# A change to a kernel

A Trainium2 kernel in raw Bass. Each change is traced through the code before it is run; then its result is given, and at the end why.

## The inputs

From the reference program:

~~~python
kernel_name = 'mk_early_fusion_embed_d1_tok_img512_r4_80a040'
~~~

The reference program's inputs, by name, type and shape:

~~~text
x: float32 [4, 128, 50, 3]
x_txt: int32 [4, 512]
L0_tok_W0: float32 [3, 64]
L0_tok_as0: float32 [4, 16]
L0_tok_ad0: float32 [4, 16]
L0_tok_bg0: float32 [64]
L0_tok_R0: float32 [3, 64]
L0_tok_g0: float32 [64]
L0_tok_b0: float32 [64]
L0_tok_W1: float32 [64, 128]
L0_tok_as1: float32 [4, 32]
L0_tok_ad1: float32 [4, 32]
L0_tok_bg1: float32 [128]
L0_tok_R1: float32 [64, 128]
L0_tok_g1: float32 [128]
L0_tok_b1: float32 [128]
L0_tok_W2: float32 [128, 64]
L0_tok_as2: float32 [4, 16]
L0_tok_ad2: float32 [4, 16]
L0_tok_bg2: float32 [64]
L0_tok_R2: float32 [128, 64]
L0_tok_g2: float32 [64]
L0_tok_b2: float32 [64]
L0_tok_fpW: float32 [3200, 128]
L0_tok_fpb: float32 [128]
L0_tok_fng: float32 [128]
L0_tok_fnb: float32 [128]
L0_tok_edge_index: int32 [2, 148]
L0_txt_conv_w: float32 [128, 8000, 3]
L0_attn_in_proj_w: float32 [4, 128, 512]
L0_attn_conv_w: float32 [4, 256, 1, 4]
L0_attn_conv_b: float32 [4, 256]
L0_attn_x_proj_w: float32 [4, 256, 128]
L0_attn_dt_w: float32 [4, 256, 256]
L0_attn_dt_b: float32 [4, 256]
L0_attn_A_log: float32 [4, 256, 64]
L0_attn_D_param: float32 [4, 256]
L0_attn_out_w: float32 [4, 256, 128]
L0_attn_ln_g: float32 [4, 128]
L0_attn_ln_b: float32 [4, 128]
L0_ffn_pos_w: float32 [128, 1, 3]
L0_ffn_pos_b: float32 [128]
L0_ffn_qkv_w: float32 [384, 128]
L0_ffn_qkv_b: float32 [384]
L0_ffn_wo_w: float32 [128, 128]
L0_ffn_wo_b: float32 [128]
~~~

## The kernel

This version passes the check below. Parts that the changes do not touch are left out, as marked.

~~~python
from contextlib import ExitStack
import numpy as np
import concourse.bass as bass
from concourse import mybir
F32 = mybir.dt.float32
BF16 = mybir.dt.bfloat16
I32 = mybir.dt.int32
ALU = mybir.AluOpType
ACT = mybir.ActivationFunctionType
AX = mybir.AxisListType
P = 128
EPS = 1e-5
B, S = 4, 640
TILES = S // P
def embed_stage(nc, T, shared):
    h_tok, x_tok, ident = shared["h_tok"], shared["x_tok"], shared["ident"]
    DM = h_tok.shape[2]
    J = T["xT"].shape[2]
    NE = T["edges"].shape[1]
    H = 4
    CIN = [T["W"][l].shape[0] for l in range(3)]
    COUT = [T["W"][l].shape[1] for l in range(3)]
# ... lines 23 to 42 left out
    with ExitStack() as ctx:
        def sb(name, shape, dt=F32):
            return ctx.enter_context(nc.sbuf_tensor("g_" + name, shape, dt))
        def ps(name, shape):
            return ctx.enter_context(nc.psum_tensor("g_" + name, shape, F32))
        def sem(name):
            return ctx.enter_context(nc.semaphore("g_" + name))
        ids = sb("ids", [P, 3, NT], I32)
        after = sb("after", [P, NT, DM])
# ... lines 52 to 58 left out
        def at(home, first, *shape):
            size = int(np.prod(shape))
            names = "abc"[:len(shape)]
            part = home[:, first:first + size]
# ... lines 63 to 162 left out
        def field(eng, reg, regs, e, first, bits, size):
# ... lines 164 to 169 left out
            return nc.s_assert_within(eng.snap(reg, min_val=0, max_val=(1 << bits) - 1), 0, J - 1,
                                      skip_runtime_bounds_check_because="the numbers are clamped to J - 1 before they are packed")
# ... lines 172 to 211 left out
        with nc.Block() as block:
            @block.sync
            def _(sp):
# ... lines 215 to 228 left out
                for pb in range(PB):
                    if pb:
                        sp.wait_ge(nrm_ready, (pb * 3 - 1) * NG)
                    for k in range(2):
                        for c in range(3):
                            sp.dma_start(x0C[CH * c:CH * c + CH, :, k, :],
                                         T["xT"][c, pb * 2:pb * 2 + 2, CAT[k]:CAT[k] + CH, :].rearrange("b j p -> j b p")
# ... lines 236 to 239 left out
            def _(pool):
# ... lines 241 to 245 left out
                pool.memset(x_tok[:], 0.0).then_inc(cleared, 1)
# ... lines 247 to 249 left out
                for k, dst in ((1, h_tok), (0, x_tok), (2, after)):
# ... lines 251 to 260 left out
                for pb in range(PB):
                    for l in range(3):
                        lp = pb * 3 + l
                        C = COUT[l] // H
# ... lines 265 to 270 left out
                        for e in range(NE):
# ... lines 272 to 274 left out
                            ins = pool.tensor_tensor(
                                slots[:, e % SLOTS[l]].rearrange("p b (h c) -> p b h c", c=C),
                                hb[l][:, :, bass.ds(j, 1), :].rearrange("p b o (h c) -> p b (o h) c", c=C),
                                E[:, :, :, e:e + 1].to_broadcast([P, 2, H, C]),
# ... lines 279 to 282 left out
            def _(act):
# ... lines 284 to 288 left out
                def blocks():
                    for j in range(CH):
                        act.activation(block0[:, j, :], wc[0][:], ACT.Copy, scale=mask[:, j:j + 1]).then_inc(block_ready, 1)
                blocks()
                act.wait_ge(loaded, N_REST * 16)
                for pb in range(PB):
                    for l in range(4):
                        n = COUT[min(l, 2)]
                        def stage(G):
# ... lines 298 to 303 left out
                            act.activation(xTs[:, G % XR, 0:w], TB[G % 2][:, 0:w], ACT.Gelu,
                                           scale=gcol[:, l - 1:l], bias=bcol[:, l - 1:l]).then_inc(xT_ready, 1)
                        def take(G):
# ... lines 307 to 309 left out
                            act.copy(hb[l][:, G // GR, G % GR * 2:G % GR * 2 + 2, :], banks(l, G)[:, :, 0:n]
# ... lines 311 to 315 left out
                        act.preload_act_table_set("natural_log_exp_and_others")
                        for bb in range(2):
                            act.wait_ge(sm_pe, lp * N_SP + 1 + bb)
                            act.copy(esT[0:2 * J, bb, :], TB[bb][0:2 * J, :]).then_inc(sm_act, 1)
                        for bb in range(2):
                            act.wait_ge(sm_pe, lp * N_SP + 3 + bb)
                            act.activation(M2[:, bb].rearrange("p (a n) -> p a n", a=2), PJ[:, 2 * bb:2 * bb + 2, 0:2 * NE],
                                           ACT.Copy, scale=0.2).then_inc(sm_act, 1)
# ... lines 324 to 326 left out
                        for bb in range(2):
                            act.wait_ge(sm_dve, lp * N_SM + 15 + bb)
                            act.activation(F2[:, bb], M2[:, bb], ACT.Ln).then_inc(sm_act, 1)
# ... lines 330 to 342 left out
            def _(pe):
# ... lines 344 to 349 left out
                for pb in range(PB):
                    for l in range(4):
# ... lines 352 to 357 left out
                        def turn(G):
# ... lines 359 to 363 left out
                            if COUT[l - 1] == P:
                                for a in range(2):
                                    ins = pe.transpose(TB[G % 2][:, a * P:(a + 1) * P], nrm[:, G % NR, a * P:(a + 1) * P], ident[:])
                            else:
                                ins = pe.transpose(TB[G % 2][:, 0:P], nrm[:, G % NR, 0:P], ident[:])
# ... lines 369 to 405 left out
                        for bb in range(2):
                            for hd in range(H):
                                ins = pe.transpose(TB[bb][0:2 * J, hd * P:(hd + 1) * P], esd[:, bb, hd, :], ident[:])
# ... lines 409 to 417 left out
            def _(v):
# ... lines 419 to 449 left out
                chain(v.tensor_tensor(mask[:], ident[0:CROW, 0:CH], ident[0:CROW, CH:2 * CH], ALU.add))
                chain(v.tensor_tensor(mask[:], mask[:], ident[0:CROW, 2 * CH:3 * CH], ALU.add))
# ... lines 452 to 495 left out
                for pb in range(PB):
                    for l in range(4):
# ... lines 498 to 562 left out
                        if l == 1:
                            C = n // H
                            v.wait_ge(sm_act, lp * N_SA + N_SA)
                            def product(e):
                                j = source_of_four(v, here, dst, e)
                                ins = v.tensor_tensor(
                                    slots[:, e % SLOTS[l]].rearrange("p b (h c) -> p b h c", c=C),
                                    hb[l][:, :, bass.ds(j, 1), :].rearrange("p b o (h c) -> p b (o h) c", c=C),
                                    E[:, :, :, e:e + 1].to_broadcast([P, 2, H, C]), ALU.mult)
# ... lines 572 to 613 left out
                xB = x_tok[:].rearrange("p (b j) c -> p b j c", b=B)
# ... lines 615 to 634 left out
                xw = xB[:, :, 1:TILES, :].rearrange("p b j c -> p b (j c)")
                link(v.tensor_tensor(hw, xw, hw, ALU.add))
# ... lines 637 to 646 left out
                for t in range(B * TILES):
                    ins = v.tensor_scalar(x_tok[:, t, :], h_tok[:, t, :], mv2[:, t, 0:1], rs2[:, t:t + 1],
                                          ALU.subtract, ALU.mult)
                link(ins)
def mamba_stage(nc, T, shared):
    x_tok, ident = shared["x_tok"], shared["ident"]
    LAYERS, DM = T["in_w"].shape[0], T["in_w"].shape[1]
    DT = T["in_w"].shape[2] // 2 // P
    NST = T["A_log"].shape[2]
    W = DT * S
    KC = T["cwr"].shape[1]
    PAD = KC - 1
# ... lines 659 to 663 left out
    NLB = LAYERS * B
    UNITS = NLB * NST
    LAST = LAYERS - 1
    OUT, TR, ZP, CV, GZ, GX, BCP, DTP, SP, UP = 1, 6, 9, 13, 21, 25, 29, 32, 40, 44
    N_TR, N_ZP, N_CV, N_BCP, N_DTP, NQ = 3, 4, 8, 3, 6, 4
    ABS, EXPA, STORE = 38, 39, 45
    STATS, RSTD, STEP, SCALE_R, NORM, SCALE, SHIFT = 48, 49, 50, 51, 52, 58, 59
    QW = W // NQ
    THIRDS = ((0, 224), (224, 448), (448, S))
    with ExitStack() as ctx:
        def sb(name, shape, dt=F32):
            return ctx.enter_context(nc.sbuf_tensor("m_" + name, shape, dt))
        def sem(name):
            return ctx.enter_context(nc.semaphore("m_" + name))
        inw = sb("inw", [P, LAYERS, 2 * DT * P])
        convw = sb("convw", [P, LAYERS, KC, DT * P])
        xw = sb("xw", [P, LAYERS, DT, 2 * NST])
        dtw = sb("dtw", [P, LAYERS, DT, DT * P])
        outw = sb("outw", [P, LAYERS, DT, DM])
        convb = sb("convb", [P, LAYERS, DT])
        dtb = sb("dtb", [P, LAYERS, DT])
        dvec = sb("dvec", [P, LAYERS, DT])
        A = sb("A", [P, LAYERS, DT, NST])
        gcol = sb("gcol", [P, LAYERS])
        bcol = sb("bcol", [P, LAYERS])
        grow = sb("grow", [P, DM])
        brow = sb("brow", [P, DM])
        diagD = sb("diagD", [P, LAYERS, DT, P])
        eps = sb("eps", [P, 1])
        threehalf = sb("threehalf", [P, 1])
        xT = sb("xT", [P, 2, PAD + S])
        sz = sb("sz", [P, 2, W])
        xc = sb("xc", [P, W])
        soft = sb("soft", [P, W])
        dt_ = sb("dt", [P, 2, DT, S])
        u = sb("u", [P, 2, DT, S])
        yz = sb("yz", [P, W])
        zdt = yz
        CB = sb("CB", [P, S])
        BC = sb("BC", [P, UB, 2 * S])
        hs = sb("hs", [P, RH, DT, S])
        cwrow = hs[:].rearrange("p r d t -> p (r d t)")[:, 0:LAYERS * KC * DT * P].rearrange(
            "p (l q n) -> p l q n", l=LAYERS, q=KC)
# ... lines 707 to 715 left out
        nmr = sb("nmr", [P, TILES])
        PS = ctx.enter_context(nc.psum_tensor("m_PS", [P, 4096], F32))
        Y = PS[:, 0:W]
        C = PS[:, 1536:2048]
        half = [PS[:, 2048:2048 + S], PS[:, 3072:3072 + S]]
        scr = nc.dram_tensor("m_scr", (2, NST, 2 * S), F32, kind="Internal").ap()
        w_loaded = [sem(f"w_loaded{l}") for l in range(LAYERS)]
        a_exp, a_ready, diag_ready, padded = sem("a_exp"), sem("a_ready"), sem("diag_ready"), sem("padded")
        convw_ready, eps_ready, halved = sem("convw_ready"), sem("eps_ready"), sem("halved")
        tr_ready, tr_taken, z_ready, z_taken = sem("tr_ready"), sem("tr_taken"), sem("z_ready"), sem("z_taken")
        cv_ready, cv_taken, sz_ready, xc_ready = sem("cv_ready"), sem("cv_taken"), sem("sz_ready"), sem("xc_ready")
        bcp_ready, bcp_taken, dtp_ready, dtp_taken = sem("bcp_ready"), sem("bcp_taken"), sem("dtp_ready"), sem("dtp_taken")
        out_ready, out_taken = sem("out_ready"), sem("out_taken")
        bc_stored = sem("bc_stored")
        tanhz_ready, tanhx_ready, ln_ready, dt_copied = sem("tanhz_ready"), sem("tanhx_ready"), sem("ln_ready"), sem("dt_copied")
        abs_ready, expabs_ready = sem("abs_ready"), sem("expabs_ready")
        dt_ready, u_ready = sem("dt_ready"), sem("u_ready")
        bc_loaded = [sem(f"bc_loaded{k}") for k in range(UB)]
        w_ready, da_ready, scan_done = sem("w_ready"), sem("da_ready"), sem("scan_done")
        c_ready, prod_ready, tail_ready, sum_done = sem("c_ready"), sem("prod_ready"), sem("tail_ready"), sem("sum_done")
        yz_ready, skip_done = sem("yz_ready"), sem("skip_done")
        ln_step = sem("ln_step")
        x_ready, scaled, shifted = sem("x_ready"), sem("scaled"), sem("shifted")
        NW = 12
        def at(g):
# ... lines 741 to 746 stand in the diff
                e = min(b, (a // 512 + 1) * 512)
                out.append((a, e))
                a = e
            return out
        with nc.Block() as block:
            @block.sync
            def _(sp):
                for l in range(LAYERS):
                    for dst, src in (
                        (cwrow[:, l], T["cwr"][l:l + 1].to_broadcast([P, KC, DT * P])),
                        (inw[:, l], T["in_w"][l]),
                        (xw[:, l, :, 0:NST], T["xw"][l, :, NST:2 * NST].rearrange("(a k) n -> k a n", k=P)),
                        (xw[:, l, :, NST:], T["xw"][l, :, 0:NST].rearrange("(a k) n -> k a n", k=P)),
                        (dtw[:, l], T["dw"][l].rearrange("(a k) n -> k a n", k=P)),
                        (outw[:, l], T["ow"][l].rearrange("(a k) n -> k a n", k=P)),
                        (convb[:, l], T["cb"][l]),
                        (dtb[:, l], T["db"][l]),
                        (dvec[:, l], T["D"][l]),
                        (A[:, l], T["A_log"][l].rearrange("(a k) n -> k a n", k=P)),
                        (gcol[:, l:l + 1], T["ln_g"][l].unsqueeze(1)),
                        (bcol[:, l:l + 1], T["ln_b"][l].unsqueeze(1)),
                    ):
                        sp.dma_start(dst, src).then_inc(w_loaded[l], 16)
                sp.dma_start(grow[:], T["ln_g"][LAST:LAST + 1, :].to_broadcast([P, DM])).then_inc(w_loaded[LAST], 16)
                sp.dma_start(brow[:], T["ln_b"][LAST:LAST + 1, :].to_broadcast([P, DM])).then_inc(w_loaded[LAST], 16)
                def store(q):
                    sp.wait_ge(bcp_taken, (q + 1) * N_BCP)
                    sp.dma_start(scr[q % 2, :, 0:S], CB[NST:2 * NST, :]).then_inc(bc_stored, 16)
                    sp.dma_start(scr[q % 2, :, S:2 * S], CB[0:NST, :]).then_inc(bc_stored, 16)
# ... lines 776 to 788 left out
            def _(pool):
                pool.memset(xT[:, :, 0:PAD], 0.0).then_inc(padded, 1)
                pool.memset(eps[:], EPS).then_inc(eps_ready, 1)
                pool.memset(threehalf[:], 1.5).then_inc(eps_ready, 1)
                for l in range(LAYERS):
                    pool.wait_ge(w_loaded[l], (NW + (2 if l == LAST else 0)) * 16)
                    pool.tensor_tensor(convw[:, l], cwrow[:, l],
                                       inw[:, l, 0:DT * P].unsqueeze(1).to_broadcast([P, KC, DT * P]), ALU.mult
                                       ).then_inc(convw_ready, 1)
                pool.wait_ge(convw_ready, LAYERS)
                def w_unit(g):
                    p, n = at(g)
                    if n == 0:
                        pool.wait_ge(u_ready, (p + 1) * NQ)
                    pool.wait_ge(bc_loaded[g % UB], (g // UB + 1) * 16)
                    if g >= RH:
                        pool.wait_ge(prod_ready, g - RH + 1)
                        pool.wait_ge(tail_ready, g - RH + 1)
                    pool.tensor_tensor(hs[:, g % RH], u[:, p % 2], BC[:, g % UB:g % UB + 1, 0:S].to_broadcast([P, DT, S]),
                                       ALU.mult).then_inc(w_ready, 1)
                def tail_unit(g):
                    pool.wait_ge(scan_done, 2 * g + 2)
                    if g >= RP:
                        pool.wait_ge(sum_done, g - RP + 1)
                    pool.tensor_tensor(pr[:, g % RP, :].rearrange("p (d t) -> p d t", d=DT)[:, :, XD:S],
                                       hs[:, g % RH, :, XD:S],
                                       BC[:, g % UB:g % UB + 1, S + XD:2 * S].to_broadcast([P, DT, XP]), ALU.mult
                                       ).then_inc(tail_ready, 1)
                for g in range(AHEAD):
                    w_unit(g)
                for g in range(UNITS):
                    if g + AHEAD < UNITS:
                        w_unit(g + AHEAD)
# ... lines 822 to 833 stand in the diff
                    ins.then_inc(ln_step, 1)
                    done[0] += 1
                def linked():
                    act.wait_ge(ln_step, done[0])
                def copy_c(g, taken=None):
                    p, n = at(g)
                    act.wait_ge(bc_loaded[g % UB], (g // UB + 1) * 16)
                    if g >= 1:
                        act.wait_ge(prod_ready, g)
                    if taken:
                        act.wait_ge(*taken)
                    act.copy(C[:, 0:XD], BC[:, g % UB, S:S + XD]).then_inc(c_ready, 1)
                def decay(g):
                    p, n = at(g)
                    l, b = place(p)
                    def one(d):
                        if n == 0 and d == 0:
                            act.wait_ge(dt_ready, (p + 1) * NQ)
                        if g >= 1:
                            act.wait_ge(scan_done, 2 * (g - 1) + d + 1)
                        act.activation(half[d], dt_[:, p % 2, d], ACT.Exp, scale=A[:, l, d, n:n + 1]).then_inc(da_ready, 1)
# ... lines 855 to 868 stand in the diff
                        k = n - ZP
                        w = W // N_ZP
# ... lines 871 to 877 stand in the diff
                        w = W // N_CV
                        d = k * w // S
# ... lines 880 to 886 stand in the diff
                        k = n - BCP
                        a, e = THIRDS[k]
# ... lines 889 to 895 stand in the diff
                        d, (a, e) = k // 3, THIRDS[k % 3]
# ... lines 897 to 930 stand in the diff
                def pre_more(q, n):
                    l, b = place(q)
                    if n == ABS:
                        act.preload_act_table_set("natural_log_exp_and_others")
                        act.wait_ge(dtp_taken, (q + 1) * N_DTP)
                        if q >= 1:
                            act.wait_ge(ln_ready, q * NQ)
                        act.activation(soft[:], zdt[:], ACT.Abs).then_inc(abs_ready, 1)
                    if n == EXPA:
                        act.wait_ge(abs_ready, q + 1)
                        act.activation(soft[:], soft[:], ACT.Exp, scale=-1.0).then_inc(expabs_ready, 1)
                def post_take(q, n):
                    l, b = place(q)
                    if OUT <= n < OUT + TILES:
                        j = n - OUT
                        act.wait_ge(out_ready, q * TILES + j + 1)
                        act.activation(x_tok[:, b * TILES + j, :], C[:, 0:DM], ACT.Identity, accum_out=total[:, j:j + 1]
                                       ).then_inc(out_taken, 1)
                        return out_taken, q * TILES + j + 1
                    return None
                def post_more(q, n):
                    l, b = place(q)
                    if n == STATS:
                        act.wait_ge(out_taken, (q + 1) * TILES)
                        link(act.mul(mean[:], total[:], 1.0 / DM))
                        linked()
                        for j in range(TILES):
                            link(act.activation(square[:, j, :], x_tok[:, b * TILES + j, :], ACT.Square, scale=-1.0,
                                                bias=mean[:, j:j + 1], accum_out=ssq[:, j:j + 1]))
                    if n == RSTD:
                        linked()
                        link(act.activation(var[:], ssq[:], ACT.Identity, scale=1.0 / DM, bias=eps[:]))
                        linked()
                        link(act.activation(rs0[:], var[:], ACT.Ln))
                        linked()
                        link(act.activation(rs0[:], rs0[:], ACT.Exp, scale=-0.5))
                    if n == STEP:
                        linked()
                        link(act.activation(step[:], rs0[:], ACT.Square))
                        linked()
                        link(act.mul(step[:], step[:], -0.5))
                        linked()
                        for j in range(TILES):
                            link(act.activation(step[:, j:j + 1], step[:, j:j + 1], ACT.Identity, scale=var[:, j:j + 1],
                                                bias=threehalf[:]))
                    if n == SCALE_R:
                        linked()
                        for j in range(TILES):
                            link(act.activation(rstd[:, j:j + 1], rs0[:, j:j + 1], ACT.Identity, scale=step[:, j:j + 1]))
                        linked()
                        link(act.mul(step[:], mean[:], -1.0))
                        linked()
                        for j in range(TILES):
                            link(act.activation(nmr[:, j:j + 1], step[:, j:j + 1], ACT.Identity, scale=rstd[:, j:j + 1]))
                    if NORM <= n < NORM + TILES:
                        j = n - NORM
# ... lines 987 to 998 stand in the diff
                for g in range(UNITS):
                    p, n = at(g)
                    if g + 2 < UNITS:
                        decay(g + 2)(0)
                    taken = pre_take(p + 1, n, (prod_ready, g + 1)) if p + 1 < NLB else None
                    if p >= 1 and not taken:
                        taken = post_take(p - 1, n)
                    if g + 1 < UNITS:
                        copy_c(g + 1, taken)
                    if g + 2 < UNITS:
                        decay(g + 2)(1)
                    if p + 1 < NLB:
                        pre_more(p + 1, n)
                    if p >= 1:
                        post_more(p - 1, n)
                for n in range(NST):
                    post_take(NLB - 1, n)
                    post_more(NLB - 1, n)
            @block.tensor
            def _(pe):
                def sum_n(g):
                    for a, e in pieces(0, W):
                        ins = pe.matmul(Y[:, a:e], ident[:], pr[:, g % RP, a:e], start=False, stop=False,
                                        skip_group_check=True)
                    ins.then_inc(sum_done, 1)
                def skip(p):
                    l, b = place(p)
                    for a, e in pieces(0, W):
                        for a2, e2 in ((a, min(e, S)), (max(a, S), e)):
                            if a2 < e2:
                                ins = pe.matmul(Y[:, a2:e2], diagD[:, l, a2 // S, :], xc[:, a2:e2], start=(a2 == a),
                                                stop=False, skip_group_check=True)
# ... lines 1031 to 1043 stand in the diff
                        k = n - ZP
# ... lines 1045 to 1051 stand in the diff
                        k = n - CV
                        w = W // N_CV
# ... lines 1054 to 1060 stand in the diff
                    if BCP <= n < BCP + N_BCP:
                        k = n - BCP
# ... lines 1063 to 1069 stand in the diff
                    if DTP <= n < DTP + N_DTP:
# ... lines 1071 to 1077 stand in the diff
                    return None
                def post_piece(q, n):
                    l, b = place(q)
                    if OUT <= n < OUT + TILES:
                        j = n - OUT
                        pe.wait_ge(yz_ready, q + 1)
                        pe.matmul(C[:, 0:DM], xT[:, q % 2, PAD + j * P:PAD + (j + 1) * P], ident[:], start=True, stop=False)
                        for d in range(DT):
                            ins = pe.matmul(C[:, 0:DM], yz[:, d * S + j * P:d * S + (j + 1) * P], outw[:, l, d, :],
                                            start=False, stop=(d == DT - 1))
# ... lines 1088 to 1100 stand in the diff
                    if p + 1 < NLB:
                        pre_piece(p + 1, n)
                    if p >= 1:
                        post_piece(p - 1, n)
                    if n >= 1:
                        pe.wait_ge(tail_ready, g)
                        sum_n(g - 1)
                    if n == 0:
                        if p >= 1:
                            pe.wait_ge(yz_ready, p)
                        skip(p)
                    if n == NST - 1:
                        pe.wait_ge(tail_ready, g + 1)
                        sum_n(g)
                for n in range(NST):
                    taken = post_piece(NLB - 1, n)
                    if taken:
# ... lines 1118 to 1129 stand in the diff
                    v.wait_ge(da_ready, 2 * g + d + 1)
                    v.tensor_tensor_scan(hs[:, g % RH, d, :], half[d], hs[:, g % RH, d, :], 0.0, ALU.mult, ALU.add
                                         ).then_inc(scan_done, 1)
                def mult(g):
                    v.wait_ge(scan_done, 2 * g + 2)
                    v.wait_ge(c_ready, g + 1)
                    if g >= RP:
                        v.wait_ge(sum_done, g - RP + 1)
                    v.tensor_tensor(pr[:, g % RP, :].rearrange("p (d t) -> p d t", d=DT)[:, :, 0:XD], hs[:, g % RH, :, 0:XD],
# ... lines 1139 to 1166 stand in the diff
                    if n == 0:
                        v.wait_ge(sum_done, (q + 1) * NST)
                        v.wait_ge(sz_ready, (q + 1) * NQ)
                        v.tensor_tensor(yz[:], Y, sz[:, q % 2, :], ALU.mult).then_inc(yz_ready, 1)
                    if l == LAST and n == SCALE:
                        v.wait_ge(x_ready, (q + 1) * TILES)
                        v.tensor_tensor(xt, xt, grow[:].unsqueeze(1).to_broadcast([P, TILES, DM]), ALU.mult
                                        ).then_inc(scaled, 1)
                    if l == LAST and n == SHIFT:
# ... lines 1176 to 1182 stand in the diff
                for g in range(UNITS):
                    p, n = at(g)
                    if g + 1 < UNITS:
                        scan(g + 1, 0)
                    mult(g)
                    if g + 1 < UNITS:
                        scan(g + 1, 1)
                    if p + 1 < NLB:
                        pre_step(p + 1, n)
                    if p >= 1:
                        post_step(p - 1, n)
                for n in range(NST):
                    post_step(NLB - 1, n)
def ffn_stage(nc, T, shared, out):
    h_tok, x_tok, ident = shared["h_tok"], shared["x_tok"], shared["ident"]
    DM = h_tok.shape[2]
    HEADS, HD = 8, DM // 8
    SCALE = float(DM) ** -0.5
    CUT = -3.0e38
    UNITS = TILES * HEADS
    PAIRS = UNITS // 2
    PER = HEADS // 2
    LONG = PAIRS + 6
    assert HEADS % 2 == 0
    VW = HD + 1
    with ExitStack() as ctx:
        def sb(name, shape, dt=F32):
            return ctx.enter_context(nc.sbuf_tensor("f_" + name, shape, dt))
        def ps(name, shape):
            return ctx.enter_context(nc.psum_tensor("f_" + name, shape, F32))
        def sem(name):
            return ctx.enter_context(nc.semaphore("f_" + name))
# ... lines 1215 to 1256 left out
        zeroed, w_loaded = sem("zeroed"), sem("w_loaded")
# ... lines 1258 to 1280 left out
        with nc.Block() as block:
            @block.sync
            def _(sp):
# ... lines 1284 to 1291 left out
                for dst, src in loads:
                    sp.dma_start(dst, src).then_inc(w_loaded, 16)
# ... lines 1294 to 1299 left out
            def _(pool):
# ... lines 1301 to 1309 left out
                pool.wait_ge(w_loaded, NLOADS * 16)
# ... lines 1311 to 1336 left out
            def _(act):
                act.wait_ge(w_loaded, NLOADS * 16)
                def prepare(b, step):
# ... lines 1340 to 1342 left out
                    elif step == 1:
                        act.wait_ge(pre_pe, b * N_PE + 1)
                        act.wait_ge(pre_pool, 2)
                        act.copy(xp[:, 1:S + 1], LGf[:, 0:S]).then_inc(pre_act, 1)
                    else:
                        act.wait_ge(pre_pe, b * N_PE + 3)
                        act.activation(kT[:], PT[:, 0:S], ACT.Identity, bias=kb[:, 0:1]).then_inc(pre_act, 1)
                for step in range(3):
                    prepare(0, step)
                for b in range(B):
                    def probT_copy(c):
# ... lines 1354 to 1356 left out
                        act.copy(probT[:, c % 4].rearrange("p j q -> p (j q)"), PT[:, 0:S]).then_inc(probT_copied, 1)
                    def exp_cut(c):
# ... lines 1359 to 1362 left out
                        act.activation(e_cut[:, k, :], cut2[:, k, :], ACT.Exp, bias=negm[:, c % 4:c % 4 + 1]
                                       ).then_inc(expcut_ready, 1)
                    def exp_all(c):
# ... lines 1366 to 1369 left out
                        act.activation(e_all[:, c % 4, :], LG[:, c % 2, 0:S], ACT.Exp, bias=negm[:, c % 4:c % 4 + 1]
                                       ).then_inc(exp_ready, 1)
                    def o_copy(t):
                        act.wait_ge(oT_ready, b * TILES + (t + 1))
                        act.copy(oT[:], R[:, 0:DM]).then_inc(oT_copied, 1)
# ... lines 1375 to 1391 left out
            def _(pe):
                pe.wait_ge(w_loaded, NLOADS * 16)
# ... lines 1394 to 1397 left out
                def prepare(b, step):
                    if step == 1:
# ... lines 1400 to 1403 left out
                        for j in range(TILES):
                            ins = pe.transpose(LGf[:, j * P:(j + 1) * P], xn[:, j, :], ident[:])
# ... lines 1406 to 1420 left out
                for b in range(B):
# ... lines 1422 to 1429 left out
                    def transposes(c):
# ... lines 1431 to 1436 left out
                        for j in range(TILES):
                            ins = pe.transpose(PT[:, j * P:(j + 1) * P], prob[:, k, j * P:(j + 1) * P], ident[:])
# ... lines 1439 to 1448 left out
                    def o_out(t, step):
                        if step == 0:
                            pe.wait_ge(o_ready, b * TILES + (t + 1))
                            pe.wait_ge(res_ready, b * TILES + t + 1)
                            pe.transpose(R[:, 0:DM], o[:], ident[:]).then_inc(oT_ready, 1)
# ... lines 1454 to 1476 left out
            def _(v):
                v.sem_inc(res_ready, 1)
                v.wait_ge(w_loaded, NLOADS * 16)
# ... lines 1480 to 1482 left out
                def prepare(b, step):
                    D0 = b * N_DVE
                    bt = slice(b * TILES, (b + 1) * TILES)
                    if step == 0:
                        v.wait_ge(pre_pool, b + 2)
                        v.tensor_tensor(h[:], h_tok[:, bt, :], x_tok[:, bt, :], ALU.add).then_inc(pre_dve, 1)
# ... lines 1489 to 1576 left out
def build(nc, T, out):
    DM = T["fpW"].shape[1]
    NST = T["A_log"].shape[2]
    with ExitStack() as ctx:
        h_tok = ctx.enter_context(nc.sbuf_tensor("h_tok", [P, B * TILES, DM], F32))
        x_tok = ctx.enter_context(nc.sbuf_tensor("x_tok", [P, B * TILES, DM], F32))
        ident = ctx.enter_context(nc.sbuf_tensor("ident", [P, P], F32))
        sel = ctx.enter_context(nc.sbuf_tensor("sel", [P, NST], BF16))
        blank = ctx.enter_context(nc.semaphore("blank"))
        with nc.Block() as block:
            @block.gpsimd
            def _(pool):
                pool.memset(ident[:], 0.0).then_inc(blank, 1)
                pool.memset(sel[:], 0.0).then_inc(blank, 1)
                pool.wait_ge(blank, 2)
                pool.affine_select(out=ident[:], in_=ident[:], compare_op=ALU.not_equal, fill=1.0, base=0,
                                   pattern=[[-1, P]], channel_multiplier=1).then_inc(blank, 1)
                for n in range(P // NST):
                    pool.wait_ge(blank, 3 + n)
                    pool.affine_select(out=sel[:], in_=sel[:], compare_op=ALU.not_equal, fill=1.0, base=-NST * n,
                                       pattern=[[-1, NST]], channel_multiplier=1).then_inc(blank, 1)
        shared = dict(h_tok=h_tok, x_tok=x_tok, ident=ident, sel=sel)
# ... lines 1599 to 1601 left out
def kernel(**inputs):
# ... lines 1603 to 1614 left out
    arrays = {
        "xT": lay(a["x"].transpose(3, 0, 2, 1)),
# ... lines 1617 to 1620 left out
        "in_w": attn("in_proj_w"), "xw": attn("x_proj_w"), "dw": attn("dt_w"), "A_log": attn("A_log"),
# ... lines 1622 to 1642 left out
~~~

## The check

Each version is built for the chip and then run in the instruction-level simulator with its race detector on. The run must end, and the outputs must be finite and agree with the reference within bounds. A version can fail by a data race, a semaphore race, a deadlock, NaN or inf, wrong values, a read of memory that it has not written, or a refusal by the build. The simulator fills memory that was never written with NaN and refuses most reads of bytes that still belong to an earlier tile. The race detector takes semaphore waits and drains, with what follows from them, as order. Queue order serves between TensorE's matmuls and transposes, except in the row-tile case below; on another engine it does not order a compute instruction's write after an earlier compute instruction's read, whatever the distance. It also counts as data races, when nothing orders them, two engines on one PSUM bank and 32-partition quadrant, reads included; two matmuls from different row tiles of one tiling mode into one bank and quadrant; and two Pool instructions in which different Q7 cores both read or both write the same 16 partitions, the cores being counted from each operand's start partition. A wait on an engine's compute instruction covers its earlier compute instructions. Most reads of SBUF or PSUM bytes last written under another tensor's name are refused, padding included.

## Change 1, to the kernel above

~~~diff
--- before.py
+++ after.py
@@ -741,6 +741,22 @@
             return g // NST, g % NST
         def place(q):
             return q // B, q % B
+        FIRST = [n for a, m in ((TR, N_TR), (CV, N_CV), (GX, NQ), (ZP, N_ZP), (GZ, NQ), (BCP, N_BCP), (DTP, N_DTP))
+                 for n in range(a, a + m)]
+        FIRST += [ABS, EXPA] + list(range(SP, SP + NQ)) + list(range(UP, UP + NQ))
+        BANKED = [n for n in FIRST if n not in (ABS, EXPA)]
+        BANKS = [PS[:, k:k + 512] for k in (1536, 2048, 3072, 0, 512, 1024)]
+        def home(q, n):
+            return BANKS[BANKED.index(n) % len(BANKS)] if q == 0 else C
+        def freed(n):
+            for a, m, sem_ in ((TR, N_TR, tr_taken), (CV, N_CV, cv_taken), (GX, NQ, xc_ready), (ZP, N_ZP, z_taken),
+                               (GZ, NQ, sz_ready), (BCP, N_BCP, bcp_taken), (DTP, N_DTP, dtp_taken), (SP, NQ, dt_ready),
+                               (UP, NQ, u_ready)):
+                if a <= n < a + m:
+                    return sem_, n - a + 1
+        def free_for(n):
+            i = BANKED.index(n) - len(BANKS)
+            return freed(BANKED[i]) if i >= 0 else None
         def pieces(a, b):
             out = []
             while a < b:
@@ -822,12 +838,13 @@
                     tail_unit(g)
             @block.scalar
             def _(act):
-                for l in range(LAYERS):
+                def weights(l):
                     act.wait_ge(w_loaded[l], (NW + (2 if l == LAST else 0)) * 16)
                     act.activation(A[:, l], A[:, l], ACT.Exp).then_inc(a_exp, 1)
+                    act.mul(convb[:, l], convb[:, l], 0.5).then_inc(halved, 1)
+                weights(0)
                 act.wait_ge(padded, 1)
                 act.wait_ge(eps_ready, 2)
-                act.mul(convb[:], convb[:], 0.5).then_inc(halved, 1)
                 act.wait_ge(halved, 1)
                 done = [0]
                 def link(ins):
@@ -855,14 +872,15 @@
                     return one
                 def pre_take(q, n, clear=None):
                     l, b = place(q)
+                    at_ = home(q, n) if q or n in BANKED else None
                     if TR <= n < TR + N_TR:
                         k = n - TR
                         act.wait_ge(tr_ready, q * N_TR + k + 1)
                         a, e = 2 * k * P, min(2 * k * P + 2 * P, S)
                         if l == 0:
-                            act.copy(xT[:, q % 2, PAD + a:PAD + e], C[:, 0:e - a]).then_inc(tr_taken, 1)
+                            act.copy(xT[:, q % 2, PAD + a:PAD + e], at_[:, 0:e - a]).then_inc(tr_taken, 1)
                         else:
-                            act.activation(xT[:, q % 2, PAD + a:PAD + e], C[:, 0:e - a], ACT.Identity,
+                            act.activation(xT[:, q % 2, PAD + a:PAD + e], at_[:, 0:e - a], ACT.Identity,
                                            scale=gcol[:, l - 1:l], bias=bcol[:, l - 1:l]).then_inc(tr_taken, 1)
                         return tr_taken, q * N_TR + k + 1
                     if ZP <= n < ZP + N_ZP:
@@ -871,7 +889,7 @@
                         act.wait_ge(z_ready, q * N_ZP + k + 1)
                         if q >= 2:
                             act.wait_ge(yz_ready, q - 1)
-                        act.activation(sz[:, q % 2, k * w:(k + 1) * w], C[:, 0:w], ACT.Identity, scale=0.5).then_inc(z_taken, 1)
+                        act.activation(sz[:, q % 2, k * w:(k + 1) * w], at_[:, 0:w], ACT.Identity, scale=0.5).then_inc(z_taken, 1)
                         return z_taken, q * N_ZP + k + 1
                     if CV <= n < CV + N_CV:
                         k = n - CV
@@ -880,7 +898,7 @@
                         act.wait_ge(cv_ready, q * N_CV + k + 1)
                         if q >= 1:
                             act.wait_ge(skip_done, q)
-                        act.activation(xc[:, k * w:(k + 1) * w], C[:, 0:w], ACT.Identity, scale=0.5, bias=convb[:, l, d:d + 1]
+                        act.activation(xc[:, k * w:(k + 1) * w], at_[:, 0:w], ACT.Identity, scale=0.5, bias=convb[:, l, d:d + 1]
                                        ).then_inc(cv_taken, 1)
                         return cv_taken, q * N_CV + k + 1
                     if BCP <= n < BCP + N_BCP:
@@ -889,7 +907,7 @@
                         act.wait_ge(bcp_ready, q * N_BCP + k + 1)
                         if q >= 1:
                             act.wait_ge(bc_stored, q * 32)
-                        act.copy(CB[:, a:e], C[:, 0:e - a]).then_inc(bcp_taken, 1)
+                        act.copy(CB[:, a:e], at_[:, 0:e - a]).then_inc(bcp_taken, 1)
                         return bcp_taken, q * N_BCP + k + 1
                     if DTP <= n < DTP + N_DTP:
                         k = n - DTP
@@ -897,34 +915,38 @@
                         act.wait_ge(dtp_ready, q * N_DTP + k + 1)
                         if q >= 1:
                             act.wait_ge(dt_ready, q * NQ)
-                        act.activation(zdt[:, d * S + a:d * S + e], C[:, 0:e - a], ACT.Identity, bias=dtb[:, l, d:d + 1]
+                        act.activation(zdt[:, d * S + a:d * S + e], at_[:, 0:e - a], ACT.Identity, bias=dtb[:, l, d:d + 1]
                                        ).then_inc(dtp_taken, 1)
                         return dtp_taken, q * N_DTP + k + 1
                     if GZ <= n < GZ + NQ:
                         k = n - GZ
-                        if k == 0:
+                        if k == 0 and q:
                             act.preload_act_table_set("exp_and_others")
                         act.wait_ge(z_taken, (q + 1) * N_ZP)
-                        act.wait_ge(*clear)
-                        act.activation(C[:, 0:QW], sz[:, q % 2, k * QW:(k + 1) * QW], ACT.Tanh).then_inc(tanhz_ready, 1)
+                        if clear:
+                            act.wait_ge(*clear)
+                        act.activation(at_[:, 0:QW], sz[:, q % 2, k * QW:(k + 1) * QW], ACT.Tanh).then_inc(tanhz_ready, 1)
                         return sz_ready, q * NQ + k + 1
                     if GX <= n < GX + NQ:
                         k = n - GX
                         act.wait_ge(cv_taken, (q + 1) * N_CV)
-                        act.wait_ge(*clear)
-                        act.activation(C[:, 0:QW], xc[:, k * QW:(k + 1) * QW], ACT.Tanh).then_inc(tanhx_ready, 1)
+                        if clear:
+                            act.wait_ge(*clear)
+                        act.activation(at_[:, 0:QW], xc[:, k * QW:(k + 1) * QW], ACT.Tanh).then_inc(tanhx_ready, 1)
                         return xc_ready, q * NQ + k + 1
                     if SP <= n < SP + NQ:
                         k = n - SP
                         act.wait_ge(expabs_ready, q + 1)
-                        act.wait_ge(*clear)
-                        act.activation(C[:, 0:QW], soft[:, k * QW:(k + 1) * QW], ACT.Ln, bias=1.0).then_inc(ln_ready, 1)
+                        if clear:
+                            act.wait_ge(*clear)
+                        act.activation(at_[:, 0:QW], soft[:, k * QW:(k + 1) * QW], ACT.Ln, bias=1.0).then_inc(ln_ready, 1)
                         return dt_ready, q * NQ + k + 1
                     if UP <= n < UP + NQ:
                         k = n - UP
                         act.wait_ge(dt_ready, (q + 1) * NQ)
-                        act.wait_ge(*clear)
-                        act.copy(C[:, 0:QW], dt_[:, q % 2].rearrange("p d t -> p (d t)")[:, k * QW:(k + 1) * QW]
+                        if clear:
+                            act.wait_ge(*clear)
+                        act.copy(at_[:, 0:QW], dt_[:, q % 2].rearrange("p d t -> p (d t)")[:, k * QW:(k + 1) * QW]
                                  ).then_inc(dt_copied, 1)
                         return u_ready, q * NQ + k + 1
                     return None
@@ -987,12 +1009,18 @@
                         linked()
                         act.activation(x_tok[:, b * TILES + j, :], x_tok[:, b * TILES + j, :], ACT.Identity,
                                        scale=rstd[:, j:j + 1], bias=nmr[:, j:j + 1]).then_inc(x_ready, 1)
-                taken = None
-                for n in range(NST):
-                    taken = pre_take(0, n, taken) or taken
+                for n in FIRST:
+                    if n == GX:
+                        act.preload_act_table_set("exp_and_others")
+                    if n == BCP:
+                        for l in range(1, LAYERS):
+                            weights(l)
+                    if n in BANKED:
+                        pre_take(0, n, free_for(n))
                     pre_more(0, n)
-                act.wait_ge(a_ready, 1)
-                copy_c(0, taken)
+                act.wait_ge(halved, LAYERS)
+                act.wait_ge(a_ready, 2)
+                copy_c(0, (u_ready, NQ))
                 for g in range(2):
                     for d in range(DT):
                         decay(g)(d)
@@ -1031,13 +1059,14 @@
                     ins.then_inc(skip_done, 1)
                 def pre_piece(q, n):
                     l, b = place(q)
+                    at_ = home(q, n) if q or n in BANKED else None
                     xq = xT[:, q % 2, :]
                     if TR <= n < TR + N_TR:
                         k = n - TR
                         if k == 0 and l >= 1:
                             pe.wait_ge(x_ready, (q - B + 1) * TILES)
                         for j in range(2 * k, min(2 * k + 2, TILES)):
-                            ins = pe.transpose(C[:, (j - 2 * k) * P:(j - 2 * k + 1) * P], x_tok[:, b * TILES + j, :], ident[:])
+                            ins = pe.transpose(at_[:, (j - 2 * k) * P:(j - 2 * k + 1) * P], x_tok[:, b * TILES + j, :], ident[:])
                         ins.then_inc(tr_ready, 1)
                         return tr_taken, q * N_TR + k + 1
                     if ZP <= n < ZP + N_ZP:
@@ -1045,7 +1074,7 @@
                         w = W // N_ZP
                         d, a = k * w // S, k * w % S
                         pe.wait_ge(tr_taken, (q + 1) * N_TR)
-                        pe.matmul(C[:, 0:w], inw[:, l, (DT + d) * P:(DT + d + 1) * P], xq[:, PAD + a:PAD + a + w], start=True,
+                        pe.matmul(at_[:, 0:w], inw[:, l, (DT + d) * P:(DT + d + 1) * P], xq[:, PAD + a:PAD + a + w], start=True,
                                   stop=True).then_inc(z_ready, 1)
                         return z_taken, q * N_ZP + k + 1
                     if CV <= n < CV + N_CV:
@@ -1054,7 +1083,7 @@
                         d, a = k * w // S, k * w % S
                         pe.wait_ge(convw_ready, l + 1)
                         for t in range(KC):
-                            ins = pe.matmul(C[:, 0:w], convw[:, l, t, d * P:(d + 1) * P], xq[:, t + a:t + a + w],
+                            ins = pe.matmul(at_[:, 0:w], convw[:, l, t, d * P:(d + 1) * P], xq[:, t + a:t + a + w],
                                             start=(t == 0), stop=(t == KC - 1))
                         ins.then_inc(cv_ready, 1)
                         return cv_taken, q * N_CV + k + 1
@@ -1063,7 +1092,7 @@
                         a, e = THIRDS[k]
                         pe.wait_ge(xc_ready, (q + 1) * NQ)
                         for d in range(DT):
-                            ins = pe.matmul(C[:, 0:e - a], xw[:, l, d, :], xc[:, d * S + a:d * S + e],
+                            ins = pe.matmul(at_[:, 0:e - a], xw[:, l, d, :], xc[:, d * S + a:d * S + e],
                                             start=(d == 0), stop=(d == DT - 1))
                         ins.then_inc(bcp_ready, 1)
                         return bcp_taken, q * N_BCP + k + 1
@@ -1071,7 +1100,7 @@
                         k = n - DTP
                         o, (a, e) = k // 3, THIRDS[k % 3]
                         for d in range(DT):
-                            ins = pe.matmul(C[:, 0:e - a], dtw[:, l, d, o * P:(o + 1) * P], xc[:, d * S + a:d * S + e],
+                            ins = pe.matmul(at_[:, 0:e - a], dtw[:, l, d, o * P:(o + 1) * P], xc[:, d * S + a:d * S + e],
                                             start=(d == 0), stop=(d == DT - 1))
                         ins.then_inc(dtp_ready, 1)
                         return dtp_taken, q * N_DTP + k + 1
@@ -1088,13 +1117,16 @@
                         ins.then_inc(out_ready, 1)
                         return out_taken, q * TILES + j + 1
                     return None
-                for l in range(LAYERS):
+                pe.wait_ge(w_loaded[0], NW * 16)
+                for n in FIRST:
+                    if TR <= n < GZ or BCP <= n < DTP + N_DTP:
+                        before = free_for(n)
+                        if before:
+                            pe.wait_ge(*before)
+                        pre_piece(0, n)
+                for l in range(1, LAYERS):
                     pe.wait_ge(w_loaded[l], (NW + (2 if l == LAST else 0)) * 16)
                 pe.wait_ge(diag_ready, 1)
-                for n in range(NST):
-                    taken = pre_piece(0, n)
-                    if taken:
-                        pe.wait_ge(*taken)
                 for g in range(UNITS):
                     p, n = at(g)
                     pe.wait_ge(prod_ready, g + 1)
@@ -1118,12 +1150,8 @@
                         pe.wait_ge(*taken)
             @block.vector
             def _(v):
-                v.wait_ge(a_exp, LAYERS)
-                v.tensor_scalar(A[:], A[:], -1.0, None, ALU.mult).then_inc(a_ready, 1)
-                for l in range(LAYERS):
-                    for d in range(DT):
-                        ins = v.tensor_scalar(diagD[:, l, d, :], ident[:], dvec[:, l, d:d + 1], None, ALU.mult)
-                ins.then_inc(diag_ready, 1)
+                v.wait_ge(a_exp, 1)
+                v.tensor_scalar(A[:, 0], A[:, 0], -1.0, None, ALU.mult).then_inc(a_ready, 1)
                 def scan(g, d):
                     if d == 0:
                         v.wait_ge(w_ready, g + 1)
@@ -1139,28 +1167,29 @@
                                     C[:, 0:XD].unsqueeze(1).to_broadcast([P, DT, XD]), ALU.mult).then_inc(prod_ready, 1)
                 def pre_step(q, n):
                     dtq = dt_[:, q % 2].rearrange("p d t -> p (d t)")
+                    at_ = home(q, n) if q or n in BANKED else None
                     uq = u[:, q % 2].rearrange("p d t -> p (d t)")
                     if GZ <= n < GZ + NQ:
                         k = n - GZ
                         r = slice(k * QW, (k + 1) * QW)
                         v.wait_ge(tanhz_ready, q * NQ + k + 1)
-                        v.scalar_tensor_tensor(sz[:, q % 2, r], C[:, 0:QW], 1.0, sz[:, q % 2, r], ALU.add, ALU.mult
+                        v.scalar_tensor_tensor(sz[:, q % 2, r], at_[:, 0:QW], 1.0, sz[:, q % 2, r], ALU.add, ALU.mult
                                                ).then_inc(sz_ready, 1)
                     if GX <= n < GX + NQ:
                         k = n - GX
                         r = slice(k * QW, (k + 1) * QW)
                         v.wait_ge(tanhx_ready, q * NQ + k + 1)
-                        v.scalar_tensor_tensor(xc[:, r], C[:, 0:QW], 1.0, xc[:, r], ALU.add, ALU.mult).then_inc(xc_ready, 1)
+                        v.scalar_tensor_tensor(xc[:, r], at_[:, 0:QW], 1.0, xc[:, r], ALU.add, ALU.mult).then_inc(xc_ready, 1)
                     if SP <= n < SP + NQ:
                         k = n - SP
                         r = slice(k * QW, (k + 1) * QW)
                         v.wait_ge(ln_ready, q * NQ + k + 1)
-                        v.scalar_tensor_tensor(dtq[:, r], zdt[:, r], 0.0, C[:, 0:QW], ALU.max, ALU.add).then_inc(dt_ready, 1)
+                        v.scalar_tensor_tensor(dtq[:, r], zdt[:, r], 0.0, at_[:, 0:QW], ALU.max, ALU.add).then_inc(dt_ready, 1)
                     if UP <= n < UP + NQ:
                         k = n - UP
                         r = slice(k * QW, (k + 1) * QW)
                         v.wait_ge(dt_copied, q * NQ + k + 1)
-                        v.tensor_tensor(uq[:, r], C[:, 0:QW], xc[:, r], ALU.mult).then_inc(u_ready, 1)
+                        v.tensor_tensor(uq[:, r], at_[:, 0:QW], xc[:, r], ALU.mult).then_inc(u_ready, 1)
                 def post_step(q, n):
                     l, b = place(q)
                     xt = x_tok[:, b * TILES:(b + 1) * TILES, :]
@@ -1176,7 +1205,14 @@
                         v.wait_ge(scaled, b + 1)
                         v.tensor_tensor(xt, xt, brow[:].unsqueeze(1).to_broadcast([P, TILES, DM]), ALU.add
                                         ).then_inc(shifted, 1)
-                for n in range(NST):
+                for n in FIRST:
+                    if n == BCP:
+                        v.wait_ge(a_exp, LAYERS)
+                        v.tensor_scalar(A[:, 1:], A[:, 1:], -1.0, None, ALU.mult).then_inc(a_ready, 1)
+                        for l in range(LAYERS):
+                            for d in range(DT):
+                                ins = v.tensor_scalar(diagD[:, l, d, :], ident[:], dvec[:, l, d:d + 1], None, ALU.mult)
+                        ins.then_inc(diag_ready, 1)
                     pre_step(0, n)
                 scan(0, 0)
                 scan(0, 1)
~~~

### Trace

1. The diff in order.
   - Setup adds `FIRST`, `BANKED`, `BANKS` (PS columns 1536, 2048, 3072, 0, 512, 1024), `home`, `freed` and `free_for`.
   - ACT prologue: `weights(l)` per layer; `halved` now counts one per layer.
   - ACT `pre_take`: `C` becomes `at_`; the `clear` waits become conditional; one preload moves.
   - ACT first pass walks `FIRST`, then waits `halved` at LAYERS, `a_ready` at 2 and `u_ready` at NQ.
   - PE `pre_piece`: `C` becomes `at_`.
   - PE first pass waits `w_loaded[0]`, walks `FIRST`, and replaces the wait on each returned `taken` with `free_for(n)`. The other `w_loaded` waits and `diag_ready` come later.
   - DVE: `A[:, 0]` is negated first; `A[:, 1:]` and `diagD` move to BCP; `C` becomes `at_`.

2. Order and banks. `BANKED` numbers TR 0-2, CV 3-10, GX 11-14, ZP 15-18, GZ 19-22, BCP 23-25, DTP 26-31, SP 32-35, UP 36-39. The six starts lie in PSUM banks 3, 4, 6, 0, 1, 2, each slice 512 fp32 wide. The widest use is w = 1280/4 = 320, so each operand stays in one bank, as the Trainium skill's PSUM page asks of a matmul output.

3. Can a bank be reused early? Index i waits for the consumer of i-6.
   - First: TR 0 to CV 5 wait for nothing in a fresh bank. CV index 6 (k=3) waits `tr_taken` at 1, the reader of bank 3.
   - Middle: ZP index 17 waits `freed(25)`, `xc_ready` at 1, the DVE read of GX k=0. BCP index 25 waits `sz_ready` at 1.
   - Last: UP index 39 waits `freed(41)`, SP k=1, `dt_ready` at 2.
   
   The bank traffic of the first pass is ordered.

4. Can the hand-over to the main loop collide? ACT reaches `copy_c(0, (u_ready, NQ))` only after u_ready = 4, the last DVE read. `decay(0)` writes banks 4-7 after that on ACT. `skip(0)` writes Y in banks 0-2 after `pe.wait_ge(prod_ready, g + 1)`, and DVE issues `mult(0)` after its whole first pass. These accesses are covered.

5. Can the walk deadlock? PE at ZP index 17 needs xc_ready 1, which needs tanhx_ready 1, then cv_taken 8. All eight CV pieces precede ZP on PE, and ACT takes CV and GX before ZP. At BCP, ACT runs `weights(l)` before `pre_take`; DVE waits `a_exp` at LAYERS there. ACT's `weights(l)` depends only on `w_loaded[l]`, so the chain ends.

6. Inputs of the matmuls: what orders PE's reads of `xT`? ACT writes them: `act.copy(xT[:, q % 2, PAD + a:PAD + e], at_[:, 0:e - a]).then_inc(tr_taken, 1)`, covering data columns 0-255, 256-511 and 512-639. Two places on PE read them in the first pass.
   - ZP: `pe.wait_ge(tr_taken, (q + 1) * N_TR)` precedes the matmul.
   - CV: the printed lines are `d, a = k * w // S, k * w % S`, then `pe.wait_ge(convw_ready, l + 1)`, then the matmul on `xq[:, t + a:t + a + w]`. No `tr_taken` wait stands there.
   
   The old walk went n = 0..15, so TR (6-8) and ZP (9-12) came before CV (13-20), and after each piece came `pe.wait_ge(*taken)`. Both covers are gone: CV now stands before ZP, and the return value of `pre_piece(0, n)` is dropped.

   Correction to the walk's range: NST must exceed 59 for STATS, NORM and SHIFT, so the old loop ran over all n below NST; the order TR, ZP, CV holds.

7. CV by hand. KC taps, w = 1280/8 = 160.
   - CV k=0 (index 3): `free_for` gives i = -3, so None. PE waits `convw_ready` at 1 and reads xT columns from 0 to past 160, which include what ACT's TR k=0 copy writes.
   - CV k=1 and k=2 (indices 4, 5): also None; k=1 reads about data columns 160-319, k=2 about 320-479, overlapping the first two copies.
   - CV k=3 (index 6): waits `tr_taken` at 1 only; a = 480, so it reads up to data column 639, which copies 1 and 2 write.
   - CV k=4 (index 7): waits tr_taken 2; a = 0 again, d = 1, whose columns lie in copy 0, so it is covered. From index 8 `tr_taken` is at 3.

8. Does another chain order k=0 after the copy? `convw_ready` comes from Pool, which waits only `w_loaded[l]` before its product; Pool waits on nothing from ACT there. It does cover the pad memset, being earlier on Pool. PE's earlier wait is `w_loaded[0]` from DMA. ACT's copy waits `tr_ready`, which orders ACT after the transpose and not PE after ACT. So no path leads from ACT's write of `xT` to PE's read.

9. Timing may decide whether the bytes are already there. ACT must do the Exp, the halving and three copies; Pool multiplies KC*256 elements per partition. Either could end first, so stale or unwritten bytes could be read, but the missing order holds on every schedule.

10. Remaining places. `halved` at 1 can only be met by layer 0, because `weights(1)` is issued after it. `convb[:, l]` for later layers is guarded by the wait at LAYERS. `diagD` is guarded by `diag_ready` before `skip`. `A[:, 1:]` and `w_loaded[0]` at NW*16 presuppose more than one layer.

11. Weighing. Bank reuse, hand-over and progress close. The unordered pair is ACT's TR copies into `xT` against PE's CV matmuls k=0 to 3, present on every schedule. The race detector should name it. A refused read of unwritten `xT` bytes is the second possibility, depending on whether Pool beats ACT. The forecast is a data race.

Verdict before the run: it fails with a data race (chance of passing: 4 in 100).

### Result

The version failed with a data race.

~~~text
RaceCondition: Single-core race (core 0)
READ(m_xT) without proper synchronization with prior op WRITE(m_xT) which is Activation instruction #781, but this READ is only synchronized with Activation instructions through #778.
Prior Instruction I-36567 : ACT TensorCopy wait:S[m_tr_ready]>=1 out=[dt.float32@m_xT_set+3:[[1286, 128], [1, 256]]] in=[dt.float32@m_PS_set+1536:[[4096, 128], [1, 256]]]  update:S[m_tr_taken]++1
Current Instruction I-47329 :  PE Matmult wait:S[m_convw_ready]>=1 out=[dt.float32@m_PS_set:[[4096, 128], [1, 160]]] in=[dt.float32@m_xT_set:[[1286, 128], [1, 160]], dt.float32@m_convw_set:[[4096, 128], [1, 128]]] start_tensor_calc=True stop_tensor_calc=False tile_size=(128, 128) tile_position=(0, 0) 
~~~

## Trying a fix

Steps 6 to 8 found it: Activation #781 is the first TR copy into m_xT (256 columns), I-47329 the CV k=0 matmul, waiting only m_convw_ready and synchronized through #778. CV must wait for all N_TR copies, as ZP already does.

~~~diff
--- before.py
+++ after.py
@@ -1082,4 +1082,5 @@
                         w = W // N_CV
                         d, a = k * w // S, k * w % S
+                        pe.wait_ge(tr_taken, (q + 1) * N_TR)
                         pe.wait_ge(convw_ready, l + 1)
                         for t in range(KC):
~~~

Every CV matmul now follows the three copies that write xT. PE issues all three transposes first and ACT takes them before CV, so the wait cannot deadlock. In the main loop ZP already asks for the same count before CV. BCP and DTP read xc behind xc_ready. The remaining risk is a second race in the reordered first pass, hidden so far; the bank reuse chain and the hand-over appear ordered, so a pass is likely. Chance of passing: 88 in 100.

The patched version passed the check.

The run confirms that the added wait ends the race, and the check found no further fault; the patched version was not run on a chip. It cures the fault. "CV must wait for all N_TR copies" is too strong: k=0 needs only the first copy, so some overlap with later copies is given up. "all three transposes" is wrong: TILES is 5, so three TR pieces hold five. For q >= 1 the wait is redundant.

## Why change 1 failed

The Trainium skill's page "Trainium Architecture — The Big Picture" gives the rule: engines run in parallel, order comes only from semaphores, and unsynced access is a real hazard. Before the change, ZP's own wait and the prologue's `pe.wait_ge(*taken)` after every piece protected CV; for q >= 1 the main loop still meets ZP first. A chip could read `xT` before the copy lands; whether it would on a given run is not tested.

The trace in hindsight. The forecast was right, with the right cause, and steps 6 to 8 decided it.

Step 6, "The old walk went n = 0..15", is false: the loop was `range(NST)`, and NST must exceed 59. The step corrects this itself.

Step 10's presupposition of more than one layer is borne out by the message: the 1286 row gives PAD 3 and KC 4, the 160 width gives W 1280 and DT 2, so 4096/(4*256) is 4 layers. Step 9's order between ACT and Pool was not tested. The possible unwritten read in step 11 has the same cause, and the patched version removes it.

To carry over. When a change reorders pieces on one engine or drops the wait after each piece, check for every moved reader which wait orders it behind the writer of its inputs, since a wait that guards reuse of the output bank need not cover them.
